# A change to a kernel

A Trainium2 kernel in raw Bass. Each change is traced through the code before it is run; then its result is given, and at the end why.

## The inputs

From the reference program:

~~~python
kernel_name = 'mk_gnn_preln_d1_gnn_r32_f8d3ec'
~~~

The reference program's inputs, by name, type and shape:

~~~text
x: float32 [50000, 128]
src: int32 [25000]
dst: int32 [25000]
L0_gnn_W1_0: float32 [256, 128]
L0_gnn_b1_0: float32 [128]
L0_gnn_W2_0: float32 [128, 128]
L0_gnn_b2_0: float32 [128]
L0_gnn_ln_g0: float32 [128]
L0_gnn_ln_b0: float32 [128]
L0_gnn_W1_1: float32 [256, 128]
L0_gnn_b1_1: float32 [128]
L0_gnn_W2_1: float32 [128, 128]
L0_gnn_b2_1: float32 [128]
L0_gnn_ln_g1: float32 [128]
L0_gnn_ln_b1: float32 [128]
~~~

## The kernel

This version passes the check below. Parts that the changes do not touch are left out, as marked.

~~~python
from contextlib import ExitStack
import concourse.bass as bass
from concourse import mybir
F32 = mybir.dt.float32
BF16 = mybir.dt.bfloat16
I32 = mybir.dt.int32
ALU = mybir.AluOpType
ACT = mybir.ActivationFunctionType
AX = mybir.AxisListType
P = 128
EPS = 1e-5
SLOPE = 0.01
HALO = 8
WIDE = P + 2 * HALO
K = 4
RX = 4
RM = 3
RB = 3
RW = 6
RO = 3
RC = 3
RH = 4
RP = 3
W = 96
PARTS = 3
HALF = P // 2
def build(nc, x, src, dst, weights, out):
    N, D = x.shape
    E = src.shape[0]
    NODE_TILES = -(-N // P)
    ROW = 2 * P
    PAIRS = -(-E // ROW)
    EDGE_TILES = 2 * PAIRS
    NPAD = -(-N // (4 * P)) * 4 * P
    SUM_TILES = NPAD // P + 1
    GROUPS = EDGE_TILES // K
    assert EDGE_TILES % K == 0
    COLS = K * P
    SLOTS = GROUPS * COLS
    SPAN = HALO + ROW + HALO
    NODE_GROUPS = NPAD // COLS
    assert NODE_GROUPS == 2 * GROUPS
    LINE = 16
    LINES = NODE_TILES // LINE + 1
    STARTS = LINES * LINE
    PB, CB = P.bit_length() - 1, LINE.bit_length() - 1
    AHEAD = 448
    LAST = N - P
    h_dram = [nc.dram_tensor(f"h{l}_rows", [NPAD, D], F32, kind="Internal").ap() for l in range(2)]
    sums_dram = nc.dram_tensor("sums_rows", [SUM_TILES * P, D], F32, kind="Internal").ap()
    dst_dram = nc.dram_tensor("dst_lines", [EDGE_TILES, WIDE], F32, kind="Internal").ap()
    count_dram = nc.dram_tensor("counts", [EDGE_TILES, PARTS, P], BF16, kind="Internal").ap()
    b_dram = nc.dram_tensor("b_rows", [SLOTS + P, D + 1], F32, kind="Internal").ap()
    part_dram = nc.dram_tensor("dst_parts", [2, EDGE_TILES, WIDE], BF16, kind="Internal").ap()
    starts_dram = nc.dram_tensor("starts", [STARTS], I32, kind="Internal").ap()
    with ExitStack() as ctx:
        def sb(name, shape, dt=F32):
            return ctx.enter_context(nc.sbuf_tensor(name, shape, dt))
        def sem(name):
            return ctx.enter_context(nc.semaphore(name))
        def per_layer(name):
            return [sem(f"{name}{l}") for l in range(2)]
        e_h1T = sb("e_h1T", [P, GROUPS, COLS])
        h1_flat = e_h1T[:, :, :].rearrange("p g c -> p (g c)")
        def over(g, shape):
            size = 1
            for n in shape[1:]:
                size *= n
            view = h1_flat[0:shape[0], g * COLS:g * COLS + size]
            names = "abc"[0:len(shape) - 1]
            sizes = {name: n for name, n in zip(names, shape[1:])}
            return view.rearrange(f"p ({' '.join(names)}) -> p {' '.join(names)}", **sizes)
        ident = sb("ident", [P, P])
# ... lines 74 to 98 left out
        LINE_OUT = 16 * (3 + PARTS)
# ... lines 100 to 112 left out
        ones_col = sb("ones_col", [P, 1])
        zero_row = sb("zero_row", [1, COLS], BF16)
        bias_rows = sb("bias_rows", [PARTS, 2, D], BF16)
        node_iota = sb("node_iota", [P, K, P])
        group_neg = sb("group_neg", [P, NODE_GROUPS])
        eps_col = sb("eps_col", [P, 1])
# ... lines 119 to 137 left out
        psum = [ctx.enter_context(nc.psum_tensor(f"psum{i}", [P, K, P], F32)) for i in range(8)]
# ... lines 139 to 153 left out
        MASKS = 9
        CONSTS = 11
        COLS_MADE = 2
# ... lines 157 to 170 left out
        earlier = over(15, [P, P])
# ... lines 172 to 179 left out
        g_root = sb("g_root", [P, 2])
        g_zero = h1_flat[:, 15 * COLS + P:15 * COLS + 2 * P]
        node_in = [sem(f"node_in{k}") for k in range(3)]
        node_vector = [sem(f"node_vector{k}") for k in range(3)]
# ... lines 184 to 190 left out
        NODE_V = [5, 7, 8]
        EDGE_V, EDGE_T = 13, 6
        e_x = sb("e_x", [P, RX, 2, K, D])
        e_n = sb("e_n", [P, 2, K, D])
        e_hT = sb("e_hT", [P, 2, COLS])
        e_hidT = sb("e_hidT", [P, COLS])
        z_rows = e_hidT[:, :].rearrange("p (k d) -> p k d", k=K)
        t_ring = [e_n[:, c, :, :] for c in range(2)] + [e_hT[:, c, :].rearrange("p (k d) -> p k d", k=K) for c in range(2)]
        RT = 4
        part_weights = sb("part_weights", [2, P], BF16)
        e_m = sb("e_m", [P, RM, K, D])
        e_count = sb("e_count", [K * PARTS, RC, COLS], BF16)
        b2_block = sb("b2_block", [K * PARTS, K, D], BF16)
        e_line = sb("e_line", [P, RB, K, WIDE])
        e_same = sb("e_same", [P, RM, K, WIDE])
        e_yT = sb("e_yT", [P, COLS])
        e_zs = sb("e_zs", [P, COLS])
        e_v = sb("e_v", [P, 2, COLS])
        e_yn = sb("e_yn", [P, K, D])
        e_rows = sb("e_rows", [P, RP, K, D + 1])
# ... lines 211 to 215 left out
        RQ = RX + RO + 1
# ... lines 217 to 235 left out
        parts_cut, parts_cast, parts_out, line_spread = sem("parts_cut"), sem("parts_cast"), sem("parts_out"), sem("line_spread")
# ... lines 237 to 252 left out
        b_h, b_z, b_m, b_e, b_f, b_p = psum[0], psum[1], psum[2], psum[5], psum[6], psum[7]
        b_y = (psum[3], psum[4])
        b_done = (b_e, b_f)
        def flat(bank):
            return bank[:, :, :].rearrange("p a b -> p (a b)")
        b_line = [flat(b)[:, 0:2 * WIDE] for b in (psum[1], psum[2])]
        def b_turn(g):
            return b_e if g < GROUPS - 2 else (b_m, b_h)[g - (GROUPS - 2)]
        def b_place(l, w):
            return b_z if l == 0 and w >= NODE_GROUPS - 6 and w % 2 else b_p
        def wait_apart(eng, semaphore, value):
            eng.wait_ge(semaphore, value)
            eng.sem_inc(waited, 1)
        def sp_general(sp):
            def node_step(k, base, n):
                table = x if k == 0 else sums_dram
                sp.dma_start(g_rows[:, 0, :], table[bass.ds(base, P), :]).then_inc(node_in[k], 16)
                if k == 2:
                    sp.dma_start(g_x[:, :], x[bass.ds(base, P), :]).then_inc(node_in[k], 16)
                wait_apart(sp, node_vector[k], NODE_V[k] * n + NODE_V[k])
                target = (h_dram[0], h_dram[1], out)[k]
                sp.dma_start(target[bass.ds(base, P), :], g_node[:, 4, :]).then_inc(node_out[k], 16)
                wait_apart(sp, node_out[k], 16 * n + 16)
# ... lines 276 to 303 left out
        def scalar_general(act):
            act.wait_ge(weights_made, 1)
            for k in range(3):
                with act.Fori(0, NODE_TILES) as n:
                    act.wait_ge(node_vector[k], NODE_V[k] * n + 2)
                    nc.scalar.activation(g_root[:, 0:1], g_mean[:, 1:2], ACT.Sqrt,
                                         bias=eps_col[:, 0:1]).then_inc(node_root[k], 1)
        def vector_general(dve):
            dve.wait_ge(blanks_made, 4)
            def node_steps(k, n, steps):
                def step(ins):
                    steps[0] += 1
                    ins.then_inc(node_vector[k], 1)
                    wait_apart(dve, node_vector[k], NODE_V[k] * n + steps[0])
                dve.wait_ge(node_in[k], (16 if k < 2 else 32) * n + (16 if k < 2 else 32))
                step(nc.vector.bn_stats(g_stats[:, :], g_rows[:, 0, :]))
                step(nc.vector.bn_aggr(g_mean[:, :], g_stats[:, :]))
# ... lines 321 to 330 left out
                step(nc.vector.tensor_tensor(g_node[:, 2, :], g_node[:, 1, :], vecs[:, k - 1, 3, :], ALU.add))
                last = g_node[:, 4, :] if k == 1 else g_node[:, 3, :]
                step(nc.vector.scalar_tensor_tensor(last, g_node[:, 2, :], SLOPE, g_node[:, 2, :], ALU.mult, ALU.max))
                if k == 2:
                    step(nc.vector.tensor_tensor(g_node[:, 4, :], g_node[:, 3, :], g_x[:, :], ALU.add))
            def edge_steps(l, t):
                count = [0]
                def step(ins):
                    count[0] += 1
                    ins.then_inc(edge_vector[l], 1)
                    wait_apart(dve, edge_vector[l], EDGE_V * t + count[0])
                dst_col = dst_cols[:, bass.ds(t, 1)]
                step(nc.vector.tensor_copy(g_key[:, :], dst_col.to_broadcast([P, P])))
# ... lines 344 to 363 left out
                step(nc.vector.tensor_tensor(g_msg[:, 1, :], psum[5][:, 0, :], g_rows[:, 2, :], ALU.add))
                assert count[0] == EDGE_V
            for k in range(3):
                if k:
# ... lines 368 to 373 left out
        def tensor_general(pe):
            for l in range(2):
                with pe.Fori(0, EDGE_TILES) as t:
                    def after(dve_steps):
                        pe.wait_ge(edge_vector[l], EDGE_V * t + dve_steps)
                    after(1)
                    nc.tensor.transpose(psum[0][:, 0, :], g_key[:, :], ident[:, :]).then_inc(edge_tensor[l], 1)
                    pe.wait_ge(edge_in[l], 48 * t + 48)
                    for c in range(2):
                        last = nc.tensor.transpose(psum[1][:, c, :], g_rows[:, c, :], ident[:, :])
                    last.then_inc(edge_tensor[l], 1)
                    after(8)
                    nc.tensor.matmul(psum[2][:, 0, :], g_hT[:, 0, :], w1d[l][:, :], start=True, stop=False)
                    nc.tensor.matmul(psum[2][:, 0, :], g_hT[:, 1, :], w1[l][:, 1, :], start=False,
                                     stop=True).then_inc(edge_tensor[l], 1)
                    after(10)
                    nc.tensor.transpose(psum[3][:, 0, :], g_hid[:, 1, :], ident[:, :]).then_inc(edge_tensor[l], 1)
                    after(11)
                    nc.tensor.matmul(psum[4][:, 0, :], g_hidT[:, :], w2[l][:, :], start=True,
                                     stop=True).then_inc(edge_tensor[l], 1)
                    after(12)
                    nc.tensor.matmul(psum[5][:, 0, :], g_same[:, 0, :], g_msg[:, 0, :], start=True,
                                     stop=True).then_inc(edge_tensor[l], 1)
        R0, R1 = 6, 4
        LINE_AHEAD = 0
        STEPS = (GROUPS + R0 + 4, GROUPS + R1 + 5)
        ACT_ROWS = GROUPS - 4
        ACT_WINDOWS = GROUPS - 2
        OWN_BANK = GROUPS - 2
        LATE = GROUPS + 2
        def active(g):
            return 0 <= g < GROUPS
        def uses(g, ring):
            return g // ring + 1
        def in_layer(l, g, ring, total):
            return uses(g, ring) + (len(range(g % ring, total, ring)) if l == 1 else 0)
        def need(eng, semaphore, count):
            if count > 0:
                eng.wait_ge(semaphore, count)
        def node_rows(table, first, blocks):
            return table[first:first + blocks * 2 * P, :].rearrange("(b p h) d -> p b (h d)", p=P, h=2)
        def node_tile(tile, blocks):
            return tile[:, 0:2 * blocks, :].rearrange("p (b h) d -> p b (h d)", h=2)
        def rest_of(first):
            blocks = (N - first) // (2 * P)
            return blocks, (N - first) % (2 * P) // 2
        def load_nodes(eng, to, w, signal):
            first = w * COLS
            if first + COLS <= N:
                eng.dma_start(node_tile(to, K // 2), node_rows(x, first, K // 2)).then_inc(signal, 16)
            else:
                blocks, rest = rest_of(first)
                eng.dma_start(node_tile(to, blocks), node_rows(x, first, blocks)).then_inc(signal, 16)
                eng.dma_start(to[0:rest, 2 * blocks:2 * blocks + 2, :],
                              x[N - 2 * rest:N, :].rearrange("(p h) d -> p h d", h=2)).then_inc(signal, 16)
        def loads_of(w):
            return 16 if w * COLS + COLS <= N else 32
        def store_nodes(eng, l, w):
            first = w * COLS
            if l == 0:
                eng.dma_start(h_dram[1][first:first + COLS, :].rearrange("(j p) d -> p j d", p=P),
                              w_out[:, w % RO, :, :]).then_inc(stored[0][w % RO], 16)
                return
            signal, rows = stored[1][w % RQ], x_ring[w % RQ]
            if first + COLS <= N:
                eng.dma_start(node_rows(out, first, K // 2), node_tile(rows, K // 2)).then_inc(signal, 16)
            else:
                blocks, rest = rest_of(first)
                eng.dma_start(node_rows(out, first, blocks), node_tile(rows, blocks)).then_inc(signal, 16)
                eng.dma_start(out[N - 2 * rest:N, :].rearrange("(p h) d -> p h d", h=2),
                              rows[0:rest, 2 * blocks:2 * blocks + 2, :]).then_inc(signal, 16)
        def all_stored(l, slot):
            ring = (RO, RQ)[l]
            return 16 * len(range(slot, NODE_GROUPS, ring)) + (16 if l == 1 and slot == (NODE_GROUPS - 1) % ring else 0)
        def line_parts(b):
            return e_line[0:2, b % RB, :, :].rearrange("p k c -> p (k c)").bitcast(BF16)[:, 0:K * WIDE]
        def windows(u):
            return range(2 * u, 2 * u + 2) if active(u) else ()
        def store_rows(eng, l, r):
            eng.wait_ge(rows_made[l], r + 1)
            eng.dma_start(b_dram[r * COLS:(r + 1) * COLS, :].rearrange("(k p) d -> p k d", p=P),
                          e_rows[:, r % RP, :, :]).then_inc(rows_out[r % RP], 16)
        def rows_landed(eng, l, u):
            last = min(u + 1, GROUPS - 1)
            for q in range(max(last - RP + 1, 0), last + 1):
                eng.wait_ge(rows_out[q % RP], 16 * in_layer(l, q, RP, GROUPS))
        def load_window(eng, starts, l, w):
            need(eng, placed[l], w - RW + 1)
            if l == 1 and w < RW:
                eng.wait_ge(placed[0], NODE_GROUPS)
            eng.load(starts, start_row[0:1, w * K:(w + 1) * K])
            for j in range(K):
                at = eng.snap(starts[j], min_val=0, max_val=E)
                eng.dma_start(w_win[0:W, w % RW, j, :], b_dram[bass.ds(at, W), :]).then_inc(win_in[w % RW], 16)
        def sp_fast(sp):
            starts = [sp.alloc_register(f"start_{j}") for j in range(K)]
            def load_windows(l, u):
                rows_landed(sp, l, u)
                for w in windows(u)[0:1 if l == 0 and u >= ACT_WINDOWS else 2]:
                    load_window(sp, starts, l, w)
            def load_line(l, b):
                need(sp, same_made[0] if l == 0 else line_spread, b - RB + 1)
                if l == 1 and b < RB:
                    sp.wait_ge(same_made[0], GROUPS)
                if l == 0:
                    sp.dma_start(e_line[:, b % RB, :, :].rearrange("p k c -> p (k c)"),
                                 dst_dram[b * K:(b + 1) * K, :].rearrange("k c -> (k c)").partition_broadcast(P)).then_inc(line_in[b % RB], 16)
                else:
                    sp.dma_start(line_parts(b), part_dram[:, b * K:(b + 1) * K, :].rearrange("h k c -> h (k c)")).then_inc(line_in[b % RB], 16)
            def load_count(l, q):
                if q >= RC:
                    if l == 0:
                        sp.wait_ge(y_summed[0], max(q - RC, 1))
                    else:
                        sp.wait_ge(m_finished, q - RC + 1)
                elif l == 1:
                    sp.wait_ge(y_summed[0], GROUPS)
                tiles = count_dram[q * K:(q + 1) * K, :, :]
                if l == 0:
                    sp.dma_start(e_count[0:PARTS, q % RC, :].rearrange("c (k i) -> c k i", k=K), tiles.rearrange("k c i -> c k i")).then_inc(count_in[q % RC], 16)
                else:
                    sp.dma_start(e_count[:, q % RC, 0:P], tiles.rearrange("k c i -> (k c) i")).then_inc(count_in[q % RC], 16)
            sp.wait_ge(parts_cast, 1)
            for h in range(2):
                halves = part_dram[h, :, :].rearrange("(p a) c -> p a c", a=2)
                for a in range(2):
                    sp.dma_start(halves[:, a, :], part_rows[h][:, a * P:a * P + WIDE]).then_inc(parts_out, 16)
            for s in range(-2, STEPS[0] + 1):
                if s == 4:
# ... lines 503 to 519 left out
            for s in range(-2, STEPS[1] + 1):
# ... lines 521 to 524 left out
                if s == -2:
                    sp.wait_ge(parts_out, 64)
                    sp.wait_ge(placed[0], NODE_GROUPS)
                    sp.dma_start(w_win[W:W + 1, :, :, 0:D].rearrange("p w k d -> p (w k) d"), const_rows[0:1, 1, :].unsqueeze(1).to_broadcast([1, RW * K, D])).then_inc(const_out, 16)
                if active(s - R1 - 2):
                    load_windows(1, s - R1 - 2)
            for slot in range(RQ):
                sp.wait_ge(stored[1][slot], all_stored(1, slot))
        def gather_first(pool, g):
            for k in range(K):
                c = g * K + k
                pool.indirect_dma_start(e_x[:, g, 0, k, :], None, x, bass.IndirectOffsetOnAxis(first_dst[:, c:c + 1], 0)).then_inc(xi_in[g], 16)
            if g == 0:
                pool.wait_ge(first_src_in, 16)
            for k in range(K):
                c = g * K + k
                pool.indirect_dma_start(e_x[:, g, 1, k, :], None, x, bass.IndirectOffsetOnAxis(first_src[:, c:c + 1], 0)).then_inc(xj_in[g], 16)
        def gather(pool, l, g):
            table = x if l == 0 else h_dram[1][0:N, :]
            slot = g % RX
            if l == 0:
                need(pool, normed, g - RX + 1)
                need(pool, i_normed, g - RX + 1)
                for k in range(K):
                    pool.indirect_dma_start(e_x[:, slot, 0, k, :], None, table,
                                            bass.IndirectOffsetOnAxis(dst_idx[:, g * K + k:g * K + k + 1], 0)).then_inc(xi_in[slot], 16)
            else:
                need(pool, z_made, g - RX + 1)
                if g < RX:
# ... lines 554 to 557 left out
        def pool_fast(pool):
            for g in range(RX, GROUPS):
                gather(pool, 0, g)
            for slot in range(RO):
                pool.wait_ge(stored[0][slot], all_stored(0, slot))
            for s in range(-2, STEPS[1] + 1):
                if active(s + 2):
                    gather(pool, 1, s + 2)
        def columns(s):
            lo = 0 if active(s - 5) else 4
            hi = 12 if active(s) else 4
            return lo, hi
        norms = [s for s in range(STEPS[0]) if columns(s)[0] < columns(s)[1]]
        def scalar_fast(act):
            starts = [act.alloc_register(f"act_start_{j}") for j in range(K)]
            def take_nodes(w):
                act.wait_ge(placed[0], w + 1)
                if w >= RO:
                    act.wait_ge(stored[0][w % RO], 16 * uses(w - RO, RO))
                nc.scalar.activation(w_out[:, w % RO, :, :], b_place(0, w)[:, :, :], ACT.Copy).then_inc(nodes_made, 1)
                late = w - 2 * (ACT_WINDOWS - 2)
                if late >= 0 and late < 2:
                    rows_landed(act, 0, GROUPS - 1)
                    load_window(act, starts, 0, 2 * (ACT_WINDOWS + late) + 1)
            def raise_nodes(w):
                act.wait_ge(placed[1], w + 1)
                act.wait_ge(nodes_made, NODE_GROUPS + max(w - 1, 0))
                nc.scalar.activation(e_v[:, w % 2, :], flat(b_p), ACT.Copy).then_inc(nodes_sloped, 1)
            def mark_last(l, r):
                if r >= RP:
                    act.wait_ge(rows_out[r % RP], 16 * in_layer(l, r - RP, RP, GROUPS))
                elif l == 1:
                    act.wait_ge(rows_out[r], 16 * len(range(r, GROUPS, RP)))
                return nc.scalar.activation(e_rows[:, r % RP, :, D], last_cols[:, r * K:(r + 1) * K], ACT.Copy)
            for s in range(STEPS[0]):
# ... lines 593 to 604 left out
                if active(g1):
                    act.wait_ge(hj_turned, g1 + 1)
                    need(act, z_summed[0], g1)
                    nc.scalar.activation(e_hT[:, 1, :], flat(b_h), ACT.Relu).then_inc(hj_copied, 1)
                if active(t):
                    act.wait_ge(y_summed[0], t + 1)
                    need(act, y_turned, t)
                    nc.scalar.activation(e_yT[:, :], flat(b_y[t % 2]), ACT.Copy).then_inc(yT_copied[0], 1)
                if active(g1):
                    act.wait_ge(hi_turned, g1 + 1)
                    nc.scalar.activation(e_hT[:, 0, :], flat(b_h), ACT.Relu).then_inc(hi_copied, 1)
                if s in norms:
                    lo, hi = columns(s)
# ... lines 618 to 620 left out
                    nc.scalar.activation(n_root[:, lo:hi], n_var[:, lo:hi], ACT.Sqrt, bias=eps_col[:, 0:1],
                                         scale=1.0 / D).then_inc(rooted[0], 1)
                for w in windows(u)[0:1 if s < LATE else 0]:
                    take_nodes(w)
                if active(n):
# ... lines 626 to 631 left out
                if active(g1):
                    act.wait_ge(z_summed[0], g1 + 1)
                    need(act, hid_made[0], g1)
                    nc.scalar.activation(e_zs[:, :], flat(b_z), ACT.Identity, bias=slope_b1[:, 0:1], scale=SLOPE).then_inc(z_sloped, 1)
                if active(r):
                    mark_last(0, r)
# ... lines 638 to 641 left out
                if active(n):
                    act.wait_ge(n_turned, n + 1)
                    need(act, leaked, n)
                    nc.scalar.activation(e_v[:, 0, :], flat(b_f), ACT.Identity, bias=high_b[:, 0:1], scale=vec_col[:, 2:3])
                    nc.scalar.activation(e_v[:, 1, :], flat(b_f), ACT.Identity, bias=low_b[:, 0:1],
                                         scale=slope_g[:, 0:1]).then_inc(scaled, 1)
                for w in windows(u)[1 if s < LATE else 0:2]:
                    take_nodes(w)
            def load_x(w):
                if w >= RQ:
                    act.wait_ge(stored[1][w % RQ], 16 * uses(w - RQ, RQ))
                elif w < RX:
                    act.wait_ge(i_normed, GROUPS)
                elif w < RX + RO:
                    act.wait_ge(stored[0][w - RX], all_stored(0, w - RX))
                else:
                    act.wait_ge(hid_made[0], GROUPS)
                load_nodes(act, x_ring[w % RQ], w, x_in[w % RQ])
            for s in range(STEPS[1] + 1):
                t, y, n, u = s - 2, s - 3, s - R1, s - R1 - 4
                for w in windows(s - R1 - 6):
                    act.wait_ge(nodes_raised, w + 1)
                    store_nodes(act, 1, w)
# ... lines 665 to 676 left out
                if active(t):
                    act.wait_ge(y_summed[1], t + 1)
                    need(act, m_finished, t)
                    if t == 0:
                        act.wait_ge(y_turned, GROUPS)
                    nc.scalar.activation(e_yT[:, :], flat(b_y[t % 2]), ACT.Copy).then_inc(yT_copied[1], 1)
                if active(y):
                    act.wait_ge(squared, y + 1)
# ... lines 685 to 687 left out
                for w in windows(u)[1:2]:
                    raise_nodes(w)
                for w in windows(s - R1 - 3):
                    load_x(w)
        def vector_fast(dve):
            def one_hot(l, w):
                dve.wait_ge(win_in[w % RW], 64 * in_layer(l, w, RW, NODE_GROUPS))
                need(dve, placed[l], w - RH + 1)
                if l == 1 and w < RH:
                    dve.wait_ge(placed[0], NODE_GROUPS)
                if l == 1:
                    nc.vector.scalar_tensor_tensor(w_oh[0:W, w % RH, :, :], node_iota[0:W, :, :], float(w * COLS),
                                                   w_win[0:W, w % RW, :, D].unsqueeze(2).to_broadcast([W, K, P]),
                                                   ALU.add, ALU.is_equal).then_inc(oh_made[1], 1)
                    return
                nc.vector.tensor_scalar(w_rel[0:W, w % RW, :], w_win[0:W, w % RW, :, D], group_neg[0:W, w:w + 1], None,
                                        ALU.add).then_inc(rel_made[l], 1)
                dve.wait_ge(rel_made[l], w + 1)
                nc.vector.tensor_tensor(w_oh[0:W, w % RH, :, :], node_iota[0:W, :, :],
                                        w_rel[0:W, w % RW, :].unsqueeze(2).to_broadcast([W, K, P]), ALU.is_equal).then_inc(oh_made[l], 1)
            def same(l, m):
# ... lines 709 to 711 left out
                if l == 1:
# ... lines 713 to 715 left out
                    for h in range(2):
                        last = nc.vector.tensor_tensor(e_same[:, m % RM, 2 * h:2 * h + 2, :], b_line[h].rearrange("p (k c) -> p k c", k=2),
                                                       dst_cols[:, m * K + 2 * h:m * K + 2 * h + 2].unsqueeze(2).to_broadcast([P, 2, WIDE]),
                                                       ALU.is_equal)
                    last.then_inc(same_made[1], 1)
                    return
                nc.vector.tensor_tensor(e_same[:, m % RM, :, :], e_line[:, m % RB, :, :],
                                        dst_cols[:, m * K:(m + 1) * K].unsqueeze(2).to_broadcast([P, K, WIDE]),
                                        ALU.is_equal).then_inc(same_made[l], 1)
            def derive_rows():
                hands = [0]
                def step(ins):
                    hands[0] += 1
                    ins.then_inc(row_hand, 1)
                    dve.wait_ge(row_hand, hands[0])
# ... lines 731 to 738 left out
                for p in range(PARTS):
                    step(nc.vector.tensor_copy(part_b[:, :, :], part_f[:, :, :]))
                    if p == 0:
                        step(nc.vector.tensor_scalar(bias_rows[:, :, :], part_b[:, :, :], ident[0:PARTS, p:p + 1], None, ALU.mult))
                    else:
                        step(nc.vector.scalar_tensor_tensor(bias_rows[:, :, :], part_b[:, :, :], ident[0:PARTS, p:p + 1],
                                                            bias_rows[:, :, :], ALU.mult, ALU.add))
                    if p < PARTS - 1:
# ... lines 747 to 750 left out
            for s in range(STEPS[0]):
# ... lines 752 to 805 left out
                if active(g1):
                    dve.wait_ge(z_sloped, g1 + 1)
                    need(dve, m_summed, g1)
                    nc.vector.scalar_tensor_tensor(e_hidT[:, :], flat(b_z), vec_col[:, 0:1], e_zs[:, :], ALU.add,
                                                   ALU.max).then_inc(hid_made[0], 1)
            def leaky_nodes(w):
                dve.wait_ge(nodes_sloped, w + 1)
                need(dve, nodes_raised, w - RT + 1)
                if w == 0:
                    dve.wait_ge(z_summed[0], GROUPS)
                p_all = e_v[:, w % 2, :].rearrange("p (k d) -> p k d", k=K)
                nc.vector.scalar_tensor_tensor(t_ring[w % RT], p_all, SLOPE, p_all, ALU.mult, ALU.max).then_inc(nodes_made, 1)
            def add_x(w):
                dve.wait_ge(nodes_made, NODE_GROUPS + w + 1)
                dve.wait_ge(x_in[w % RQ], 16 * uses(w, RQ) + loads_of(w) - 16)
                nc.vector.tensor_tensor(x_ring[w % RQ], t_ring[w % RT], x_ring[w % RQ], ALU.add).then_inc(nodes_raised, 1)
            for s in range(STEPS[1]):
                n, o, u = s - R1, s - R1 - 3, s - R1 - 5
                if active(n):
                    dve.wait_ge(rooted[1], n + 1)
                    nc.vector.reciprocal(q_inv[:, n % 2, :], q_root[:, n % 2, :]).then_inc(inv_made[1], 1)
                    dve.wait_ge(inv_made[1], n + 1)
                    dve.wait_ge(last_set, n + 1)
                    for k in range(K):
                        last = nc.vector.scalar_tensor_tensor(e_rows[:, n % RP, k, 0:D], b_done[n % 2][:, k, :], q_inv[:, n % 2, k:k + 1],
                                                              g_row[:, :], ALU.mult, ALU.mult)
                    last.then_inc(rows_made[1], 1)
                for w in windows(u):
                    leaky_nodes(w)
                if active(s):
                    dve.wait_ge(z_summed[1], s + 1)
                    dve.wait_ge(xj_in[s % RX], 64 * in_layer(1, s, RX, GROUPS))
                    need(dve, hid_made[1], s)
                    if s == 0:
                        dve.wait_ge(m_summed, GROUPS)
                    nc.vector.tensor_tensor(z_rows[:, :, :], b_h[:, :, :], e_x[:, s % RX, 1, :, :], ALU.add).then_inc(z_made, 1)
                    dve.wait_ge(z_made, s + 1)
                    need(dve, y_summed[1], s - RM + 1)
                    if s == 0:
                        dve.wait_ge(y_summed[0], GROUPS)
                    nc.vector.scalar_tensor_tensor(e_m[:, s % RM, :, :], z_rows[:, :, :], SLOPE, z_rows[:, :, :],
                                                   ALU.mult, ALU.max).then_inc(hid_made[1], 1)
                for w in windows(u):
                    add_x(w)
                if active(s):
                    same(1, s)
                for w in windows(o):
                    one_hot(1, w)
        def tensor_fast(pe):
            def place(l, w):
                pe.wait_ge(oh_made[l], w + 1)
                if l == 0:
                    need(pe, nodes_made, w if b_place(0, w - 1) is b_place(0, w) else w - 1)
                    if b_place(0, w) is b_z:
                        pe.wait_ge(hid_made[0], GROUPS)
                    if w == 0:
                        pe.wait_ge(const_out, 16)
                else:
                    need(pe, nodes_sloped, w)
                    if w == 0:
                        pe.wait_ge(nodes_made, NODE_GROUPS)
                        pe.wait_ge(const_out, 32)
                for j in range(K):
                    if l == 0:
                        last = nc.tensor.matmul(b_place(l, w)[:, j, :], w_oh[0:W + 1, w % RH, j, :], w_win[0:W + 1, w % RW, j, 0:D], start=True,
                                                stop=True)
                    else:
                        at = j % 2 * HALF
                        for h in range(2):
                            last = nc.tensor.matmul(b_p[at:at + HALF, j // 2 * 2 + h, :], w_oh[0:W + 1, w % RH, j, h:P:2],
                                                    w_win[0:W + 1, w % RW, j, 0:D], start=True, stop=True)
                last.then_inc(placed[l], 1)
            def sum_same(l, y, made):
                def add_same(g, k, lo, hi, bank, at, stop):
                    return nc.tensor.matmul(flat(b_y[bank % 2])[:, at:at + hi - lo], e_m[:, g % RM, k, :], e_same[:, g % RM, k, lo:hi],
                                            start=False, stop=stop)
                need(pe, yT_copied[l], y - 1)
                if l == 1 and y < 2:
                    pe.wait_ge(yT_copied[0], GROUPS)
                if l == 0:
                    if y == 0:
                        pe.wait_ge(consts_made, 1)
                    pe.wait_ge(count_in[y % RC], 16 * uses(y, RC))
                    nc.tensor.matmul(flat(b_y[y % 2]), bias_rows[:, 0, :], e_count[0:PARTS, y % RC, :], start=True, stop=False)
                else:
                    nc.tensor.matmul(flat(b_y[y % 2]), zero_row[0:1, 0:P], zero_row[0:1, :], start=True, stop=False)
                pe.wait_ge(made, y + 1)
                pe.wait_ge(same_made[l], y + 1)
                if y:
                    add_same(y, 0, 0, HALO, y - 1, COLS - HALO, True).then_inc(y_summed[l], 1)
                add_same(y, 0, HALO, WIDE, y, 0, False)
                if y:
                    add_same(y - 1, K - 1, WIDE - HALO, WIDE, y, 0, False)
                for k in range(1, K - 1):
                    add_same(y, k, 0, WIDE, y, k * P - HALO, False)
                last = add_same(y, K - 1, 0, WIDE - HALO, y, (K - 1) * P - HALO, y == GROUPS - 1)
                if y == GROUPS - 1:
                    last.then_inc(y_summed[l], 1)
            def turn_sums(t):
                pe.wait_ge(yT_copied[0], t + 1)
                if t < OWN_BANK:
                    need(pe, y_normed, t)
                else:
                    pe.wait_ge(m_made, GROUPS)
                    pe.wait_ge(hi_copied, GROUPS)
                for k in range(K):
                    last = nc.tensor.transpose(b_turn(t)[:, k, :], e_yT[:, k * P:k * P + P], ident[:, :])
                last.then_inc(y_turned, 1)
            for s in range(STEPS[0]):
                g1, g2, y, t, n, r, u = s - 1, s - 2, s - 3, s - 4, s - 5, s - R0, s - R0 - 4
                if active(g2):
                    need(pe, m_made, g2)
                    pe.wait_ge(hid_made[0], g2 + 1)
                    for k in range(K):
                        last = nc.tensor.matmul(b_m[:, k, :], e_hidT[:, k * P:k * P + P], w2[0][:, :], start=True, stop=True)
                    last.then_inc(m_summed, 1)
                if active(g1):
                    pe.wait_ge(normed, g1 + 1)
                    need(pe, hi_copied, g1)
                    for k in range(K):
                        last = nc.tensor.transpose(b_h[:, k, :], e_n[:, 1, k, :], ident[:, :])
                    last.then_inc(hj_turned, 1)
                if active(y):
                    sum_same(0, y, m_made)
                if active(g1):
                    pe.wait_ge(i_normed, g1 + 1)
                    pe.wait_ge(hj_copied, g1 + 1)
                    for k in range(K):
                        last = nc.tensor.transpose(b_h[:, k, :], e_n[:, 0, k, :], ident[:, :])
                    last.then_inc(hi_turned, 1)
                if s < LATE:
                    for w in windows(u)[0:1]:
                        place(0, w)
                if active(g1):
                    need(pe, hid_made[0], g1)
                    nc.tensor.matmul(flat(b_z), w1[0][:, 1, :], e_hT[:, 1, :], start=True, stop=False)
                    pe.wait_ge(hi_copied, g1 + 1)
                    nc.tensor.matmul(flat(b_z), w1d[0][:, :], e_hT[:, 0, :], start=False, stop=True).then_inc(z_summed[0], 1)
                if active(r):
                    pe.wait_ge(leaked, r + 1)
                    need(pe, rows_made[0], r)
                    for k in range(K):
                        last = nc.tensor.matmul(b_f[:, k, :], e_h1T[:, r, k * P:k * P + P], w1[1][:, 1, :], start=True, stop=True)
                    last.then_inc(rows_summed, 1)
                if s < LATE:
                    for w in windows(u)[1:2]:
                        place(0, w)
                if active(t) and t >= OWN_BANK:
                    turn_sums(t)
                if active(n):
                    pe.wait_ge(y_normed, n + 1)
                    need(pe, rows_made[0], n)
                    for k in range(K):
                        last = nc.tensor.transpose(b_f[:, k, :], e_yn[:, k, :], ident[:, :])
                    last.then_inc(n_turned, 1)
                if active(t) and t < OWN_BANK:
                    turn_sums(t)
                if s >= LATE:
                    for w in windows(u):
                        place(0, w)
            for s in range(STEPS[1]):
                y, t, u = s - 1, s - 3, s - R1 - 4
                if active(s):
                    pe.wait_ge(line_in[s % RB], 16 * in_layer(1, s, RB, GROUPS))
                    need(pe, same_made[1], s)
                    if s == 0:
                        pe.wait_ge(m_made, GROUPS)
                        pe.wait_ge(hid_made[0], GROUPS)
                        pe.wait_ge(y_normed, GROUPS)
                        pe.wait_ge(nodes_made, NODE_GROUPS)
                    for h in range(2):
                        last = nc.tensor.matmul(b_line[h], part_weights[:, :], line_parts(s)[:, h * 2 * WIDE:(h + 1) * 2 * WIDE], start=True, stop=True)
                    last.then_inc(line_spread, 1)
                    need(pe, z_made, s)
                    if s == 0:
                        pe.wait_ge(hi_copied, GROUPS)
                        pe.wait_ge(leaked, GROUPS)
                    for k in range(K):
                        last = nc.tensor.matmul(b_h[:, k, :], e_h1T[:, s, k * P:k * P + P], w1d[1][:, :], start=True, stop=True)
                    last.then_inc(z_summed[1], 1)
                for w in windows(u)[0:1]:
                    place(1, w)
                if active(t):
                    need(pe, rows_made[1], t - 1)
                    if t == 0:
                        pe.wait_ge(y_normed, GROUPS)
                    if t == 1:
                        pe.wait_ge(scaled, GROUPS)
                        pe.wait_ge(rows_made[0], GROUPS)
                    pe.wait_ge(count_in[t % RC], 16 * in_layer(1, t, RC, GROUPS))
                    if t == 0:
                        pe.wait_ge(block_out, 16 * K)
                    nc.tensor.matmul(flat(b_done[t % 2]), e_count[:, t % RC, 0:P], b2_block[:, :, :].rearrange("p k d -> p (k d)"), start=True, stop=False)
                    pe.wait_ge(yT_copied[1], t + 1)
                    for k in range(K):
                        last = nc.tensor.matmul(b_done[t % 2][:, k, :], e_yT[:, k * P:k * P + P], w2c[:, :], start=False, stop=(k == K - 1))
                    last.then_inc(m_finished, 1)
                if active(y):
                    sum_same(1, y, hid_made[1])
                for w in windows(u)[1:2]:
                    place(1, w)
        block = ctx.enter_context(nc.Block())
        @block.sync
        def _(sp):
            sp.wait_ge(masks_made, MASKS)
            full, rest = E // ROW, E % ROW
            for c, a in enumerate((src, dst)):
                sp.dma_start(edge_rows[0:full, c, HALO:HALO + ROW],
                             a[0:full * ROW].rearrange("(p c) -> p c", c=ROW)).then_inc(edges_loaded, 16)
                sp.dma_start(edge_rows[full:PAIRS, c, HALO:HALO + rest],
                             a[full * ROW:E].rearrange("(p c) -> p c", p=1)).then_inc(edges_loaded, 16)
            sp.dma_start(edge_rows[0:full - 1, 1, HALO + ROW:SPAN],
                         dst[ROW:full * ROW].rearrange("(p c) -> p c", c=ROW)[:, 0:HALO]).then_inc(edges_loaded, 16)
            sp.dma_start(edge_rows[full - 1:full, 1, HALO + ROW:SPAN],
                         dst[full * ROW:full * ROW + HALO].rearrange("(p c) -> p c", p=1)).then_inc(edges_loaded, 16)
            sp.dma_start(edge_rows[1:full + 1, 1, 0:HALO],
                         dst[0:full * ROW].rearrange("(p c) -> p c", c=ROW)[:, ROW - HALO:ROW]).then_inc(edges_loaded, 16)
            for l in range(2):
                W1, b1, W2, b2, g, b = weights[l]
                sp.dma_start(w1[l][:, :, :], W1.rearrange("(a p) n -> p a n", a=2)).then_inc(weights_loaded, 16)
                sp.dma_start(w2[l][:, :], W2).then_inc(weights_loaded, 16)
                for c, v in enumerate((b1, b2, g, b)):
                    sp.dma_start(vec_row[0:1, l, c, :], v.rearrange("(a d) -> a d", a=1)).then_inc(weights_loaded, 16)
                    if l == 0 and c != 1:
                        sp.dma_start(vec_col[:, c:c + 1], v.rearrange("(d a) -> d a", a=1)).then_inc(weights_loaded, 16)
            sp.wait_ge(edges_cast, 1)
            sp.wait_ge(consts_set, CONSTS)
            lines = dst_dram[:, :].rearrange("(p a) c -> p a c", a=2)
            line = edge_rows_f[:, 1, :]
            sp.dma_start(lines[:, 0, :], line[:, 0:WIDE]).then_inc(line_out, 16)
            sp.dma_start(lines[:, 1, :], line[:, P:P + WIDE]).then_inc(line_out, 16)
            sp.dma_start(b_dram[SLOTS:SLOTS + P, :], blank[:, :]).then_inc(line_out, 16)
            sp.wait_ge(table_made, 1)
# ... lines 1039 to 1054 left out
        def _(pool):
# ... lines 1056 to 1059 left out
            pool.iota(edge_rows[:, 1, HALO + ROW:SPAN], pattern=[[1, HALO]], base=NPAD + P, channel_multiplier=0).then_inc(masks_made, 1)
            pool.memset(ident[:, :], 0.0).then_inc(blanks_made, 1)
            pool.memset(earlier[:, :], 1.0).then_inc(blanks_made, 1)
            pool.memset(lower_lines[:, :], 1.0).then_inc(blanks_made, 1)
            pool.iota(number[:, 0:LINES], pattern=[[1, LINES]], base=0, channel_multiplier=0,
                      allow_small_or_imprecise_dtypes=True).then_inc(masks_made, 1)
            pool.wait_ge(blanks_made, 3)
            pool.affine_select(out=ident[:, :], in_=ident[:, :], compare_op=ALU.not_equal, fill=1.0, base=0,
                               pattern=[[-1, P]], channel_multiplier=1).then_inc(masks_made, 1)
            pool.affine_select(out=lower_lines[:, :], in_=lower_lines[:, :], compare_op=ALU.is_gt, fill=0.0, base=0,
                               pattern=[[1, LINES]], channel_multiplier=-1).then_inc(masks_made, 1)
            pool.iota(even_rate[:, :], pattern=[[P * E // N, NODE_TILES]], base=0, channel_multiplier=0,
                      allow_small_or_imprecise_dtypes=True).then_inc(masks_made, 1)
            pool.iota(group_neg[:, :], pattern=[[-COLS, NODE_GROUPS]], base=0, channel_multiplier=0,
                      allow_small_or_imprecise_dtypes=True).then_inc(masks_made, 1)
            pool.affine_select(out=earlier[:, :], in_=earlier[:, :], compare_op=ALU.is_gt, fill=0.0, base=0,
                               pattern=[[-1, P]], channel_multiplier=1).then_inc(blanks_made, 1)
            pool.iota(lane_dump[:, :], pattern=[[0, 1]], base=NPAD, channel_multiplier=1,
                      allow_small_or_imprecise_dtypes=True).then_inc(blanks_made, 1)
            pool.iota(node_iota[:, :, :], pattern=[[P, K], [1, P]], base=0, channel_multiplier=0,
                      allow_small_or_imprecise_dtypes=True).then_inc(blanks_made, 1)
            pool.wait_ge(first_dst_in, 16)
            for g in range(RX):
# ... lines 1083 to 1091 left out
        def _(act):
            act.dma_start(first_dst[:, :], dst[0:RX * COLS].rearrange("(c p) -> p c", p=P), allow_slow_non_contiguous=True).then_inc(first_dst_in, 16)
            act.dma_start(first_src[:, :], src[0:RX * COLS].rearrange("(c p) -> p c", p=P), allow_slow_non_contiguous=True).then_inc(first_src_in, 16)
            act.wait_ge(consts_set, 1)
            nc.scalar.activation(root_dump[:, :], eps_col[:, :], ACT.Sqrt)
            act.wait_ge(masks_made, MASKS)
            nc.scalar.activation(ident_b[:, :], ident[0:PAIRS, 0:PAIRS], ACT.Copy).then_inc(ident_cast, 1)
            act.wait_ge(dst_taken, 1)
            for k in range(2):
# ... lines 1101 to 1118 left out
        def _(dve):
# ... lines 1120 to 1133 left out
            def step(ins):
                hands[0] += 1
                ins.then_inc(hand, 1)
                dve.wait_ge(hand, hands[0])
# ... lines 1138 to 1153 left out
            for half in range(2):
                ts = slice(half * PAIRS, (half + 1) * PAIRS)
                for to, part, width, op in ((in_line, 0, LINES, ALU.is_equal), (below_col, 1, LINE, ALU.is_lt)):
                    last = nc.vector.tensor_tensor(to[:, ts, 0:width], dst_part[:, part, ts].unsqueeze(2).to_broadcast([P, PAIRS, width]),
                                                   number[:, 0:width].unsqueeze(1).to_broadcast([P, PAIRS, width]), op)
                last.then_inc(counted, 1)
# ... lines 1160 to 1212 left out
        def _(pe):
            pe.wait_ge(masks_made, MASKS)
            pe.wait_ge(edges_cast, 1)
            for k in range(2):
                for c in range(3):
                    at = HALO + k * P + (c == 2)
                    line = edge_rows_f[:, min(c, 1), at:at + P]
                    last = nc.tensor.transpose(psum[k][:, c, 0:PAIRS], line, ident[0:PAIRS, 0:PAIRS])
            last.then_inc(turned, 1)
            for t in range(EDGE_TILES):
# ... lines 1223 to 1228 left out
            pe.wait_ge(wrongs_made, 1)
            nc.tensor.matmul(psum[2][0:1, 0, 0:1], wrongs[:, :], ones_col[0:PAIRS, :], start=True, stop=True)
            pe.wait_ge(lines_counted, 1)
            nc.tensor.matmul(psum[2][0:LINES, 2, 0:1], lower_lines[:, :], line_counts[:, :], start=True, stop=True).then_inc(turned, 1)
            pe.wait_ge(weights_loaded, 16 * 15)
            for l in range(2):
                last = nc.tensor.matmul(psum[3 + l][:, :, :], ones_row[0:1, :], vec_row[0:1, l, :, :], start=True, stop=True)
            last.then_inc(vecs_spread, 1)
            pe.wait_ge(no_edge_made, 1)
            nc.tensor.matmul(psum[5][0:1, 1, :], no_edge_col[:, :], w1[1][:, 0, :], start=True, stop=True).then_inc(const_summed, 1)
            pe.wait_ge(ident_cast, 1)
            pe.wait_ge(shifts_made, 1)
# ... lines 1241 to 1250 left out
def kernel(x, src, dst, L0_gnn_W1_0, L0_gnn_b1_0, L0_gnn_W2_0, L0_gnn_b2_0, L0_gnn_ln_g0, L0_gnn_ln_b0,
# ... lines 1252 to 1260 left out
    for name, a in given.items():
        a = _np.ascontiguousarray(a)
        arrays[f"in_{name}"] = a
        aps[name] = nc.dram_tensor(f"in_{name}", a.shape, mybir.dt.from_np(a.dtype), kind="ExternalInput").ap()
    out = nc.dram_tensor("out", list(aps["x"].shape), F32, kind="ExternalOutput").ap()
# ... lines 1266 to 1270 left out
~~~

## The check

Each version is built for the chip and then run in the instruction-level simulator with its race detector on. The run must end, and the outputs must be finite and agree with the reference within bounds. A version can fail by a data race, a semaphore race, a deadlock, NaN or inf, wrong values, a read of memory that it has not written, or a refusal by the build. The simulator fills memory that was never written with NaN and refuses most reads of bytes that still belong to an earlier tile.

## Change 1, to the kernel above

~~~diff
--- before.py
+++ after.py
@@ -852,6 +852,8 @@
                 for w in windows(o):
                     one_hot(1, w)
         def tensor_fast(pe):
+            ident_bits = ident[:, :].bitcast(BF16)[:, 0:P]
+            iota_bits = node_iota[:, :, :].rearrange("p k d -> p (k d)").bitcast(BF16)[:, 0:COLS]
             def place(l, w):
                 pe.wait_ge(oh_made[l], w + 1)
                 if l == 0:
@@ -875,6 +877,9 @@
                             last = nc.tensor.matmul(b_p[at:at + HALF, j // 2 * 2 + h, :], w_oh[0:W + 1, w % RH, j, h:P:2],
                                                     w_win[0:W + 1, w % RW, j, 0:D], start=True, stop=True)
                 last.then_inc(placed[l], 1)
+            def keep_busy(to, count):
+                for _ in range(count):
+                    nc.tensor.matmul(to, ident_bits, iota_bits[:, 0:to.shape[1]], start=True, stop=True)
             def sum_same(l, y, made):
                 def add_same(g, k, lo, hi, bank, at, stop):
                     return nc.tensor.matmul(flat(b_y[bank % 2])[:, at:at + hi - lo], e_m[:, g % RM, k, :], e_same[:, g % RM, k, lo:hi],
@@ -888,6 +893,7 @@
                     pe.wait_ge(count_in[y % RC], 16 * uses(y, RC))
                     nc.tensor.matmul(flat(b_y[y % 2]), bias_rows[:, 0, :], e_count[0:PARTS, y % RC, :], start=True, stop=False)
                 else:
+                    keep_busy(flat(b_y[y % 2]), 6 if y < R1 + 4 else 0)
                     nc.tensor.matmul(flat(b_y[y % 2]), zero_row[0:1, 0:P], zero_row[0:1, :], start=True, stop=False)
                 pe.wait_ge(made, y + 1)
                 pe.wait_ge(same_made[l], y + 1)
@@ -963,6 +969,7 @@
                 if s >= LATE:
                     for w in windows(u):
                         place(0, w)
+                    keep_busy(flat(b_y[(GROUPS - 2) % 2]), 6)
             for s in range(STEPS[1]):
                 y, t, u = s - 1, s - 3, s - R1 - 4
                 if active(s):
@@ -983,6 +990,8 @@
                     for k in range(K):
                         last = nc.tensor.matmul(b_h[:, k, :], e_h1T[:, s, k * P:k * P + P], w1d[1][:, :], start=True, stop=True)
                     last.then_inc(z_summed[1], 1)
+                    if s == 0:
+                        keep_busy(flat(b_y[0]), 16)
                 for w in windows(u)[0:1]:
                     place(1, w)
                 if active(t):
~~~

### Trace

1. The hunks, in diff order.
- Top of `tensor_fast`: `ident_bits` is a BF16 view of `ident`, [128, 128]. `iota_bits` is a BF16 view of `node_iota`, [128, 512].
- After `place`: helper `keep_busy(to, count)` issues `count` matmuls into `to` with start and stop both True, with no wait and no increment.
- `sum_same`, layer 1 branch: 6 of them into `b_y[y % 2]` (psum[3] or psum[4]) for `y < R1 + 4` = 8.
- Layer 0 tail, `s >= LATE`: 6 into `b_y[(GROUPS - 2) % 2]`.
- Layer 1, `s == 0`: 16 into `b_y[0]` after `z_summed[1]`.

2. Operands. `ident` is [128, 128] F32; bitcast gives 256 BF16 columns, cut to 128. `node_iota` flattens to 512 F32 columns, 1024 BF16, cut to 512. `to` is [128, 512], so `to.shape[1]` is 512 and the moving slice is whole. The output is 512 fp32, one 2 KiB bank, which the Trainium skill's PSUM page gives as the limit of one matmul. Both inputs are BF16 in SBUF, both start at partition 0, and the output is fp32. The bitcast has the form of `line_parts`. Legal.

3. Could a half-word decode as NaN or inf? 1.0 is 0x3F800000, giving halves 0x0000 and 0x3F80: 0 and 1. The first 256 floats of `node_iota` hold 0 to 255, which need at most 7 fraction bits; low halves are 0 and high halves are ordinary BF16 values. All products are finite.

4. Who writes these bytes before the first read? `ident` is filled by Pool's `affine_select`, counted in `masks_made`, and the PE block opens with `pe.wait_ge(masks_made, MASKS)`. `node_iota` is written by Pool's iota, counted in `blanks_made`, for which no PE wait is printed. The first `keep_busy` follows `place(0, w)`, which waits `oh_made[0] >= w + 1`; that increment sits on a DVE instruction reading `node_iota[0:W]`, so one iota precedes it through DVE, provided DVE itself waited for it. That DVE wait lies in left-out lines; DVE's own reads of the tensor need it too. The printed lines show no later writer of either tensor.

5. Layer 0 tail. `over(15, ...)` implies at least 16 groups; take `GROUPS` = 16 as a small example (25000 edges give 49): `LATE` 18, `STEPS[0]` 26, `OWN_BANK` 14, target `b_y[0]`. Does bank psum[3] still hold live sums at s = 18? There y = 15: `sum_same(0, 15)` writes its main part to `b_y[1]` and its first 8 columns to bank 14 % 2 = 0, incrementing `y_summed[0]` to 15. ACT then copies t = 14 from `b_y[0]` and raises `yT_copied[0]` to 15. Is PE held for that copy? Yes: t = 14 is not below `OWN_BANK`, so `turn_sums(14)` runs before the place block and waits `yT_copied[0] >= 15`. The 6 matmuls come afterwards. No overwrite and no bank conflict.

6. At s = 19, t = 15: ACT reads `b_y[1]` while PE writes `b_y[0]`, a different bank; `turn_sums(15)` transposes into `b_h`. For s = 20 to 25, `sum_same` is inactive and no printed line reads psum[3]. If `GROUPS` were another value, `(GROUPS - 2) % 2` still names the bank released by that same wait.

7. Layer 1, s = 0: 16 matmuls into psum[3]. In the example its last layer 0 reader was the t = 14 copy, already waited for; for any `GROUPS` the last `turn_sums` waited for `yT_copied[0]` of `GROUPS`. The preceding `z_summed[1]` increment is on an earlier matmul into `b_h` and stays there.

8. `sum_same(1, y)`. For y = 0 (s = 1), `pe.wait_ge(yT_copied[0], GROUPS)` precedes the branch. For y = 2, `need(pe, yT_copied[1], 1)` means t = 0 has left `b_y[0]`. For y = 7, the need is 6, so t = 5 has left `b_y[1]`. Could the new matmuls erase part of y - 1? That sum is in the other bank, and its tail columns are added later in the same call. At y = 8 and above the count is 0.

9. Does the junk leak into the sums? The next instruction multiplies `zero_row` into all 512 columns and 128 partitions with start True. By the Trainium skill's PSUM page, that clears the bits of the bank and overwrites, so every later `add_same` adds to zero. The order among the writes is PE's own: the skill's TensorE page says matmuls start and complete in program order. ACT reads only after `y_summed[1]`, on a later matmul.

10. Can an added instruction block? None waits or increments, so every semaphore count is unchanged and no new cycle exists. Left-out DVE lines 752 to 805 are not printed; no printed line gives DVE a read of `b_y` at these points.

11. Weighing: no fault was found. The riskiest access is the layer 0 tail write to `b_y[(GROUPS - 2) % 2]` right after ACT's last copy out of it, closed by `pe.wait_ge(yT_copied[0], t + 1)` in `turn_sums(GROUPS - 2)`. The extra matmuls give discarded results only. The forecast is that the version passes.

Verdict before the run: it passes the check (chance of passing: 92 in 100).

### Result

The version passed the check. It also gave the right result on a Trainium2 chip.

## Why change 1 passed

A near version failed with a data race:

~~~text
PsumBankConflict: PSUM bank conflict (core 0): DVE READ(psum1) and the earlier PE WRITE(psum1) both use PSUM bank 1, partitions 0-31, and nothing orders them: the earlier instruction is PE instruction #2307 and engine DVE is only synchronized with PE instructions through #2283.
Prior Instruction I-21156 :  PE Matmult out=[dt.float32@psum1_set+288:[[512, 128], [1, 224]]] in=[dt.bfloat16@node_iota_set:[[1024, 128], [1, 224]], dt.bfloat16@ident_set:[[256, 128], [1, 128]]] start_tensor_calc=True stop_tensor_calc=True tile_size=(128, 128) tile_position=(0, 0) 
[cut]
~~~

From that version to this one:

~~~diff
--- before.py
+++ after.py
@@ -855,5 +855,4 @@
             ident_bits = ident[:, :].bitcast(BF16)[:, 0:P]
             iota_bits = node_iota[:, :, :].rearrange("p k d -> p (k d)").bitcast(BF16)[:, 0:COLS]
-            unread = flat(psum[1])[:, 2 * WIDE:COLS]
             def place(l, w):
                 pe.wait_ge(oh_made[l], w + 1)
@@ -895,4 +894,5 @@
                     nc.tensor.matmul(flat(b_y[y % 2]), bias_rows[:, 0, :], e_count[0:PARTS, y % RC, :], start=True, stop=False)
                 else:
+                    keep_busy(flat(b_y[y % 2]), 6 if y < R1 + 4 else 0)
                     nc.tensor.matmul(flat(b_y[y % 2]), zero_row[0:1, 0:P], zero_row[0:1, :], start=True, stop=False)
                 pe.wait_ge(made, y + 1)
@@ -991,5 +991,6 @@
                         last = nc.tensor.matmul(b_h[:, k, :], e_h1T[:, s, k * P:k * P + P], w1d[1][:, :], start=True, stop=True)
                     last.then_inc(z_summed[1], 1)
-                    keep_busy(unread, 24 if s < 2 else 10 if s < R1 + 5 else 0)
+                    if s == 0:
+                        keep_busy(flat(b_y[0]), 16)
                 for w in windows(u)[0:1]:
                     place(1, w)
~~~

The added matmuls write whole PSUM banks that another engine also reads, so the risk is a read that is not ordered with them. They target `b_y` banks after the copy out of them has been waited for. In the layer 0 tail at s = 51 (`GROUPS` is 49), `turn_sums(47)` runs first and its `pe.wait_ge(yT_copied[0], t + 1)` waits for 48, the ACT copy of `b_y[1]`. In layer 1, `pe.wait_ge(yT_copied[0], GROUPS)` and `need(pe, yT_copied[l], y - 1)` hold PE before the fillers of `sum_same`. The `zero_row` matmul with `start=True` then overwrites the filler; the Trainium skill's PSUM page says such a matmul clears the bank's bits.

The near version put its layer 1 fillers in `unread`, columns 288 to 511 of psum[1]. The message prints that output: `psum1_set+288`, 224 columns, with a DVE read of bank 1. The printed code has the layer 1 `same` read `b_line[0]`, columns 0 to 287 of that bank, so it is likely the reader. Those fillers came after the `line_spread` and `z_summed[1]` increments, so no wait printed here covers them. Disjoint columns do not help: the message and the PSUM page both judge by bank and partitions. Moving the fillers to `b_y` removes that write.

The trace in hindsight. The forecast was right. Steps 5, 7 and 8 decided it: the waits on `yT_copied` before each filler.

Step 6 is false in "At s = 19, t = 15: ACT reads `b_y[1]` while PE writes `b_y[0]`" as to PE's trip: in that example of 16 groups, at s = 19 `turn_sums(15)` waits for `yT_copied[0]` of 16 before the fillers, so that copy is done. In that example only the s = 18 fillers can overlap it, in the other bank, so the conclusion stands.

Step 4 (DVE's wait for `node_iota`) and step 10 (no DVE read of `b_y`) rested on left-out lines, and `GROUPS` = 16 was only an example: the inputs give 49. The clean run reported no race there on the checked inputs; the chip run gave the right result.

To carry over. When dummy matmuls are added to keep TensorE busy, check that every other engine's last read of the target bank has been waited for before them, and that its next read waits for an increment that comes after them; unread columns of a bank that is still being read are not free.
